# A change to a kernel

A Trainium2 kernel in raw Bass. Each change is traced through the code before it is run; then its result is given, and at the end why.

## The inputs

From the reference program:

~~~python
kernel_name = 'mk_decoder_preln_d1_seqx_r8_6cd3f8'
~~~

The reference program's inputs, by name, type and shape:

~~~text
x: float32 [8, 128, 256]
ctx_2048: float32 [8, 128, 256]
L0_attn_Wq: float32 [256, 256]
L0_attn_bq: float32 [256]
L0_attn_Wk: float32 [256, 64]
L0_attn_bk: float32 [64]
L0_attn_Wv: float32 [256, 64]
L0_attn_bv: float32 [64]
L0_attn_Wo: float32 [256, 256]
L0_attn_bo: float32 [256]
L0_ffn_gate_w: float32 [16, 256]
L0_ffn_sgate_w: float32 [1, 256]
L0_ffn_w13: float32 [16, 352, 256]
L0_ffn_w2: float32 [16, 256, 176]
L0_ffn_shared_gate_up_w: float32 [1408, 256]
L0_ffn_shared_down_w: float32 [256, 704]
~~~

## The kernel

This version passes the check below. Parts that the changes do not touch are left out, as marked.

~~~python
from contextlib import ExitStack
import numpy as np
import concourse.bass as bass
from concourse import mybir
F32 = mybir.dt.float32
F32R = mybir.dt.float32r
BF16 = mybir.dt.bfloat16
U32 = mybir.dt.uint32
U16 = mybir.dt.uint16
I32 = mybir.dt.int32
ALU = mybir.AluOpType
ACT = mybir.ActivationFunctionType
AX = mybir.AxisListType
B, T, D = 8, 128, 256
NH, DH, NG = 16, 16, 4
PAD = 32
BLK = 4
TILES = 4
STK = 64
KC = D // 128
QKV = NH * DH + 2 * NG * DH
ROT = NH * DH + NG * DH
TOPK = 4
NE, HE, HS = 16, 176, 704
SC = -(-HS // 128)
NCO = NE + 1
NG2 = NCO + 1
HALF = 512
NHALF = B * T // HALF
HB = B // NHALF
WROW = KC * 256 + D
GU = 2 * HE
REGION = B * T
# ... lines 34 to 40 stand in the diff
EPS = 1e-5
MASKED = -1e30
# ... lines 43 to 49 stand in the diff
            return ctx.enter_context(nc.sbuf_tensor(name, shape, dt))
        def bank(name, dt=F32):
            return ctx.enter_context(nc.psum_tensor(name, [128, 2048 // mybir.dt.size(dt)], dt))
        def sem(name):
            return ctx.enter_context(nc.semaphore(name))
        base = -(-nc.sbuf_base // 32) * 32
        cursor = [base]
        def place(name, shape, dt=F32):
            n = 1
            for extent in shape[1:]:
                n *= extent
            at = cursor[0]
            cursor[0] = at + -(-n * mybir.dt.size(dt) // 32) * 32
            return nc.alloc_sbuf_tensor_at(name, shape, dt, offset=at)
        ident = place("ident", [128, 128])
        ident_b = place("ident_b", [128, 128], BF16)
        masks = place("masks", [128, 2, BLK * 128], BF16)
        zero_b = place("zero_b", [128, HALF], BF16)
        gate = place("gate", [128, KC, NG2])
        gate_h = place("gate_h", [128, KC, NG2], F32R)
        gate_l = place("gate_l", [128, KC, NG2], F32R)
# ... lines 71 to 81 stand in the diff
        rstd1 = place("rstd1", [128, B + 2])
        stat2 = place("stat2", [128, 2, 6])
        mv2 = place("mv2", [128, 2, 2])
        ve2 = place("ve2", [128, 2])
        rstd2 = place("rstd2", [128, 2])
        neg_max = place("neg_max", [128, TILES, BLK])
        inv = place("inv", [128, NH])
        inv_c = place("inv_c", [128, NH])
        spare = place("spare", [128, 4])
        x = place("x", [128, B + 2, D])
        x2 = place("x2", [128, B, D])
        xn3 = place("xn3", [128, D])
        xth = place("xth", [128, KC, B * T], F32R)
        xtl = place("xtl", [128, KC, B * T], F32R)
        sw_h = place("sw_h", [128, SC, WROW], F32R)
        sw_l = place("sw_l", [128, SC, WROW], F32R)
        top_l = place("top_l", [128, B])
        ex_g = place("ex_g", [128, B])
        ex_g1 = place("ex_g1", [128, B])
        ex_sum = place("ex_sum", [128, B])
        ex_inv = place("ex_inv", [128, B])
        sig = place("sig", [128, B])
        coef = place("coef", [128, B, TOPK])
# ... lines 105 to 111 stand in the diff
        table = place("table", [1, 2 * NBLK], I32)
        shared_at = cursor[0]
        sw_raw = place("sw_raw", [128, WROW])
        cursor[0] = shared_at
        ex = place("ex", [128, B, NE])
        top_v = place("top_v", [128, B, 8])
# ... lines 118 to 124 stand in the diff
        after_experts = cursor[0]
        cursor[0] = experts_at
        yg = place("yg", [128, B, TOPK, D])
        cursor[0] = after_experts
        self_at = cursor[0]
        wqkv = place("wqkv", [128, KC, QKV])
        wo = place("wo", [128, KC, D])
        rope = place("rope", [128, 2, ROT])
        bqkv = place("bqkv", [128, QKV])
        bo = place("bo", [128, D])
        xn1 = place("xn1", [128, D])
        xt1 = place("xt1", [128, KC, 128])
        qkv = place("qkv", [128, QKV])
# ... lines 138 to 146 left out
        attn = place("attn", [128, D])
# ... lines 148 to 157 left out
        ctx_sb = place("ctx_sb", [128, B, D])
        xn2 = place("xn2", [128, D])
        qc_stk = place("qc_stk", [128, NH, STK], F32R)
        ctx_rows = place("ctx_rows", [128, D])
# ... lines 162 to 164 left out
        ktc = place("ktc", [128, 2, BLK, 128], F32R)
        probs = place("probs", [128, TILES, BLK, 128])
        probs_t = place("probs_t", [128, TILES, BLK, 128])
        values_tc = place("values_tc", [128, BLK, 128])
        attn_c = place("attn_c", [128, D])
        after_cross = cursor[0]
        cursor[0] = cross_at
        xb = place("xb", [128, RB, D])
        w2 = place("w2", [128, RB, KC, D])
        xbt = place("xbt", [128, 2, KC, 128])
        sg = place("sg", [128, 2, HE])
        hb = place("hb", [128, 2, D])
        hbt = place("hbt", [128, 2, KC, 128])
        yb = place("yb", [128, RB, D])
# ... lines 179 to 185 stand in the diff
        ps_g, ps_u, ps_y = [pb[5], pb[0]], [pb[4], pb[1]], [pb[3], pb[6]]
# ... lines 187 to 193 stand in the diff
        def ranks_of(i):
            n = LOTS[i].stop - LOTS[i].start
            return ps_w[:, RANKS_AT[i]:RANKS_AT[i] + NE * n].rearrange("p (b e) -> p b e", e=NE)
        x_first = sem("x_first")
        x_rest = sem("x_rest")
        ctx_loaded = sem("ctx_loaded")
        ident_loaded = sem("ident_loaded")
        wqkv_loaded = sem("wqkv_loaded")
        rope_loaded = sem("rope_loaded")
        masks_loaded = sem("masks_loaded")
        wo_loaded = sem("wo_loaded")
        gate_loaded = sem("gate_loaded")
        zeros_ready = sem("zeros_ready")
# ... lines 207 to 257 left out
        qc_psum = sem("qc_psum")
        qtc_ready = sem("qtc_ready")
        x3_ready = sem("x3_ready")
        xn3_ready = sem("xn3_ready")
        xt3_psum = sem("xt3_psum")
        xth_ready = sem("xth_ready")
        xtl_ready = sem("xtl_ready")
        logits_psum = sem("logits_psum")
        route = sem("route")
        shifted_ready = sem("shifted_ready")
        exps_ready = sem("exps_ready")
        mask_ready = sem("mask_ready")
        rank_psum = sem("rank_psum")
# ... lines 271 to 277 stand in the diff
        ends_psum = sem("ends_psum")
        after_ready = sem("after_ready")
        table_psum = sem("table_psum")
        table_ready = sem("table_ready")
        w13_loaded = sem("w13_loaded")
        sw_loaded = sem("sw_loaded")
        swh_ready = sem("swh_ready")
        swl_ready = sem("swl_ready")
        up_psum = sem("up_psum")
        silu_ready = sem("silu_ready")
        hid_ready = sem("hid_ready")
        hidh_ready = sem("hidh_ready")
        hidl_ready = sem("hidl_ready")
        down_done = sem("down_done")
        yt_ready = sem("yt_ready")
        rows_turned = sem("rows_turned")
# ... lines 294 to 300 stand in the diff
        gu_psum = sem("gu_psum")
        sg_ready = sem("sg_ready")
        hb_ready = sem("hb_ready")
        hbt_psum = sem("hbt_psum")
        hbt_ready = sem("hbt_ready")
        yb_psum = sem("yb_psum")
        yb_ready = sem("yb_ready")
        gathered = [sem(f"gathered{b}") for b in range(B)]
        x_out_ready = sem("x_out_ready")
        y_stored = sem("y_stored")
        block = ctx.enter_context(nc.Block())
        SELF, CROSS = 0, 1
        @block.sync
        def _(sp):
            sp.dma_start(x[:, 0:2, :], x_in[0:2].rearrange("b p d -> p b d")).then_inc(x_first, 16)
            sp.dma_start(wqkv[:, :, :], wqkv_in.rearrange("(k p) n -> p k n", p=128)).then_inc(wqkv_loaded, 16)
            sp.dma_start(rope[:, :, :], rope_in).then_inc(rope_loaded, 16)
            sp.dma_start(x[:, 2:B, :], x_in[2:B].rearrange("b p d -> p b d")).then_inc(x_rest, 16)
            sp.dma_start(ctx_sb[:, :, :], ctx_in.rearrange("b p d -> p b d")).then_inc(ctx_loaded, 16)
            sp.dma_start(gate[:, :, :], gate_in.rearrange("(k p) n -> p k n", p=128)).then_inc(gate_loaded, 16)
            sp.dma_start(iota[:, :], iota_in.partition_broadcast(128)).then_inc(gate_loaded, 16)
# ... lines 322 to 327 stand in the diff
                sp.dma_start(w13[:, es, :, :], w13_in[:, es, :, :]).then_inc(w13_loaded, 16)
            for c in range(1, SC):
                sp.wait_ge(swl_ready, c)
# ... lines 331 to 336 stand in the diff
                                     zero_b[:, :].bitcast(F32).unsqueeze(1).broadcast_to([128, REGION // 128, D])
                                     ).then_inc(rows_zeroed, 16)
            def load_rows(n):
                if n >= RB:
# ... lines 341 to 371 stand in the diff
            sp.wait_ge(y_stored, 16 * B)
        @block.gpsimd
        def _(pool):
            pool.memset(zero_b[:, :], 0.0).then_inc(zeros_ready, 1)
            pool.memset(expo[:, :], -0.5).then_inc(pads_ready, 1)
            pool.memset(q_stk[:, :, :].bitcast(F32), 0.0).then_inc(pads_ready, 1)
            pool.memset(k_stk[:, :, :].bitcast(F32), 0.0).then_inc(pads_ready, 1)
            pool.memset(v_pad[:, :, :], 1.0).then_inc(pads_ready, 1)
            pool.wait_ge(pads_ready, 4)
            pool.wait_ge(var1_ready, 1)
            pool.tensor_tensor(rstd1[:, 0:2], ve1[:, 0:2], expo[:, 0:2], ALU.pow).then_inc(rstd1_ready, 1)
            pool.wait_ge(ident_loaded, 16)
            pool.tensor_copy(ident_b[:, :], ident[:, :]).then_inc(ident_b_ready, 1)
            def turn(f):
# ... lines 386 to 389 left out
                pool.tensor_tensor(turned[:, :], qkv[:, 0:ROT], rope[:, 0, :], ALU.mult).then_inc(rope_step, 1)
                pool.tensor_tensor(other[:, :, 0, :], halves[:, :, 1, :], sines[:, :, 0, :], ALU.mult).then_inc(rope_step, 1)
                pool.tensor_tensor(other[:, :, 1, :], halves[:, :, 0, :], sines[:, :, 1, :], ALU.mult).then_inc(rope_step, 1)
# ... lines 393 to 395 left out
                pool.tensor_tensor(qk[:, :], turned[:, :], swapped[:, :], ALU.add).then_inc(qk_ready, 1)
# ... lines 397 to 407 left out
            for b in range(B):
                ins = pool.tensor_tensor(x2[:, b, :], x[:, b, :], bo[:, :], ALU.add)
# ... lines 410 to 416 left out
            def pad_context(c):
                if not isinstance(c, int) or c:
                    pool.wait_ge(values_psum[CROSS], 2 * c)
                pool.tensor_copy(c_pad[:, :, :, 0:DH],
                                 ctx_sb[:, bass.ds(c, 1), :].rearrange("p b (j g d) -> p (b j) g d", j=BLK, g=TILES)
                                 ).then_inc(c_pad_ready, 1)
            def stack_context(c):
                first = isinstance(c, int) and c == 0
                source = ctx_sb[:, bass.ds(c, 1), :]
# ... lines 426 to 429 left out
                pool.tensor_copy(parts[:, :, 0:3:2, :], source.rearrange("p b (h d) -> p (b h) d", h=NH)
                                 .unsqueeze(2).broadcast_to([128, NH, 2, DH])).then_inc(ctx_high, 1)
# ... lines 432 to 436 left out
            def split_shared(c):
                pool.wait_ge(sw_loaded, 16 * c + 16)
                pool.tensor_copy(sw_h[:, bass.ds(c, 1), :].rearrange("p c n -> p (c n)"), sw_raw[:, :]).then_inc(swh_ready, 1)
                pool.wait_ge(swh_ready, c + 1)
                pool.tensor_tensor(sw_l[:, bass.ds(c, 1), :].rearrange("p c n -> p (c n)"), sw_raw[:, :],
                                   sw_h[:, bass.ds(c, 1), :].rearrange("p c n -> p (c n)").bitcast(F32), ALU.subtract
                                   ).then_inc(swl_ready, 1)
            def keep_rows(b):
                pool.wait_ge(xn3_ready, b + 1)
                pool.tensor_copy(x[:, bass.ds(b, 1), :].rearrange("p b d -> p (b d)"), xn3[:, :]).then_inc(xn3_kept, 1)
# ... lines 447 to 457 left out
                if tail_on:
                    keep_rows(t - 2)
                    split_shared(t - 2)
                inverse_deviation(SELF, t)
            iteration(0, False, False)
            iteration(1, True, False)
            with pool.Fori(2, B) as t:
                iteration(t, True, True)
            pad_context(B - 1)
            inverse_deviation(CROSS, B - 2)
            keep_rows(B - 2)
            def scatter(b):
# ... lines 470 to 482 stand in the diff
            inverse_deviation(CROSS, B - 1)
            keep_rows(B - 1)
            for b in range(2, EARLY):
                scatter(b)
            pool.wait_ge(xn3_kept, B)
# ... lines 488 to 498 stand in the diff
            act.dma_start(bqkv[:, :], bqkv_in.partition_broadcast(128)).then_inc(rope_loaded, 16)
            act.dma_start(masks[:, :, :].bitcast(U16), masks_in).then_inc(masks_loaded, 16)
            act.dma_start(bo[:, :], bo_in.partition_broadcast(128)).then_inc(wo_loaded, 16)
            act.dma_start(wo[:, :, :], wo_in.rearrange("(k p) n -> p k n", p=128)).then_inc(wo_loaded, 16)
            def front_a(f):
                act.wait_ge(xt1_psum, f + 1)
                act.activation(xt1[:, :, :], ps_w[:, 0:KC * 128].rearrange("p (k n) -> p k n", k=KC), ACT.Copy
                               ).then_inc(xt1_ready, 1)
            def front_c(f, u):
                act.wait_ge(q_psum, 2 * f + u + 1)
                act.activation(qt[:, u, :, :], ps_q[:, :].rearrange("p (j n) -> p j n", j=BLK), ACT.Copy, scale=SCALE
                               ).then_inc(qt_ready, 1)
# ... lines 511 to 537 left out
            def take_xth(b, source):
                act.wait_ge(xt3_psum, b + 1)
                act.activation(xth[:, :, bass.ds(b * T, T)],
# ... lines 541 to 637 left out
            for n in range(NBLK):
                if n + 1 < NBLK:
                    block_gate(n + 1)
                take_hidden_t(n)
                if n + 2 < NBLK:
# ... lines 643 to 650 left out
        def _(dve):
            def one(ap, i):
                return ap[:, bass.ds(i, 1), :].rearrange("p b d -> p (b d)")
            links = [0]
            def link(ins):
                links[0] += 1
                ins.then_inc(chain1, 1)
                dve.wait_ge(chain1, links[0])
            def first_norms(bs):
# ... lines 660 to 666 left out
                dve.tensor_scalar(ve1[:, bs], mv1[:, bs, 1], EPS, None, ALU.add).then_inc(var1_ready, 1)
            def front_n(f):
                if not isinstance(f, int) or f:
                    dve.wait_ge(xt1_psum, f)
                dve.tensor_scalar(xn1[:, :], one(x, f), mv1[:, bass.ds(f, 1), 0], rstd1[:, bass.ds(f, 1)], ALU.subtract, ALU.mult).then_inc(xn1_ready, 1)
            def front_r(f):
                dve.wait_ge(qkv_psum, f + 1)
                dve.tensor_tensor(qkv[:, :], ps_w[:, 0:QKV], bqkv[:, :], ALU.add).then_inc(qkv_ready, 1)
# ... lines 675 to 679 left out
            def front_p(f):
                queries, keys, q_parts, k_parts = stacks()
                dve.wait_ge(qk_ready, f + 1)
                dve.tensor_copy(q_parts[:, :, 0:2, :], queries.unsqueeze(2).broadcast_to([128, NH, 2, DH])
                                ).then_inc(qk_high, 1)
                dve.tensor_copy(k_parts[:, :, 0:3:2, :], keys.unsqueeze(2).broadcast_to([128, NG, 2, DH])
# ... lines 686 to 701 left out
            def row_max(kind, b, u):
                for g in (2 * u, 2 * u + 1):
                    dve.wait_ge(scores_psum[kind], 4 * b + g + 1)
                    dve.tensor_reduce(neg_max[:, g, :], ps_s[g].rearrange("p (j n) -> p j n", j=BLK), AX.X, ALU.max,
# ... lines 706 to 710 left out
            def normalise(kind, b, inverse, result):
# ... lines 712 to 715 left out
                if kind == SELF:
                    heads = heads.rearrange("p (j g) c -> p j g c", j=BLK)
                    dve.tensor_tensor(result[:, :].rearrange("p (g j d) -> p j g d", g=NG, j=BLK), heads[:, :, :, 0:DH],
                                      inverse[:, :].rearrange("p (j g) -> p j g", j=BLK).unsqueeze(3).broadcast_to([128, BLK, NG, DH]),
                                      ALU.mult).then_inc(attn_ready[kind], 1)
                else:
                    dve.tensor_tensor(result[:, :].rearrange("p (h d) -> p h d", h=NH), heads[:, :, 0:DH],
                                      inverse[:, :].unsqueeze(2).broadcast_to([128, NH, DH]), ALU.mult
# ... lines 724 to 726 left out
            def statistics(kind, b):
# ... lines 728 to 735 left out
                dve.tensor_scalar(ve2[:, kind:kind + 1], mv2[:, kind, 1:2], EPS, None, ALU.add
                                  ).then_inc(ve_ready[kind], 1)
            def cross_rows(b):
                normalise(CROSS, b, inv_c, attn_c)
                dve.wait_ge(attn_ready[CROSS], b + 1)
                dve.tensor_tensor(one(x2, b), attn_c[:, :], one(x2, b), ALU.add).then_inc(x3_ready, 1)
            def third_norm(b):
                dve.wait_ge(rstd_ready[CROSS], b + 1)
                dve.tensor_scalar(xn3[:, :], one(x2, b), mv2[:, CROSS, 0:1], rstd2[:, CROSS:CROSS + 1],
                                  ALU.subtract, ALU.mult).then_inc(xn3_ready, 1)
            def second_norm(b):
                dve.wait_ge(rstd_ready[SELF], b + 1)
                dve.tensor_scalar(xn2[:, :], one(x2, b), mv2[:, SELF, 0:1], rstd2[:, SELF:SELF + 1],
                                  ALU.subtract, ALU.mult).then_inc(xn2_ready, 1)
            def stack_queries(b):
# ... lines 751 to 753 left out
                dve.tensor_copy(parts[:, :, 0:2, :], queries.unsqueeze(2).broadcast_to([128, NH, 2, DH])
# ... lines 755 to 758 left out
            def take_xtl(b, source):
                dve.wait_ge(xth_ready, b + 1)
                cols = bass.ds(b * T, T)
                dve.tensor_tensor(xtl[:, :, cols], source[:, 0:KC * 128].rearrange("p (k n) -> p k n", k=KC),
                                  xth[:, :, cols].bitcast(F32), ALU.subtract).then_inc(xtl_ready, 1)
            def iteration(t, cross_on, tail_on):
# ... lines 765 to 803 left out
                dve.tensor_tensor(one(x2, t), ps_w[:, 0:D], one(x2, t), ALU.add).then_inc(x2_ready, 1)
                statistics(SELF, t)
                if isinstance(t, int):
                    dve.wait_ge(rstd1_ready, 2)
                front_n(t + 2)
            dve.wait_ge(x_first, 16)
            first_norms(slice(0, 2))
            dve.wait_ge(rstd1_ready, 1)
            front_n(0)
            dve.wait_ge(rope_loaded, 32)
            front_r(0)
            dve.wait_ge(pads_ready, 4)
            front_p(0)
            front_l(0)
            front_v(0)
            front_k(0)
# ... lines 820 to 826 stand in the diff
                              ).then_inc(gate_l_ready, 1)
            iteration(1, True, False)
            dve.wait_ge(rstd1_ready, 3)
            with dve.Fori(2, B) as t:
                iteration(t, True, True)
            def over(ap, n):
                return ap.unsqueeze(2).broadcast_to([128, ap.shape[1], n])
            def route_shift(i):
                bs = LOTS[i]
                dve.wait_ge(logits_psum, i + 1)
                link(dve.tensor_reduce(top_l[:, bs], logits_of(i)[:, :, 0:NE], AX.X, ALU.max))
                dve.tensor_tensor(ex[:, bs, :], logits_of(i)[:, :, 0:NE], over(top_l[:, bs], NE), ALU.subtract
                                  ).then_inc(shifted_ready, 1)
            def route_top(i):
                bs = LOTS[i]
                dve.wait_ge(exps_ready, 2 * i + 2)
                dve.tensor_scalar(ex_g1[:, bs], ex_g[:, bs], 1.0, None, ALU.add).then_inc(chain1, 1)
                dve.tensor_reduce(ex_sum[:, bs], ex[:, bs, :], AX.X, ALU.add).then_inc(chain1, 1)
# ... lines 845 to 855 left out
                link(dve.tensor_copy(top_f[:, bs, :], top_i[:, bs, :]))
            def route_pick(i):
                bs = LOTS[i]
                nb = bs.stop - bs.start
                dve.tensor_tensor(coef[:, bs, :], top_v[:, bs, 0:TOPK], over(ex_inv[:, bs], TOPK), ALU.mult).then_inc(chain1, 1)
                links[0] += 1
                link(dve.tensor_tensor(picked[:, 0:nb, :, :], iota[:, :].unsqueeze(1).unsqueeze(1).broadcast_to([128, nb, TOPK, NE]),
                                       top_f[:, bs, 0:TOPK].unsqueeze(3).broadcast_to([128, nb, TOPK, NE]), ALU.is_equal))
                dve.tensor_reduce(mask[:, bs, :], picked[:, 0:nb, :, :].rearrange("p b k e -> p b e k"), AX.X, ALU.max
                                  ).then_inc(mask_ready, 1)
            def route_slots(i):
                bs = LOTS[i]
                nb = bs.stop - bs.start
                dve.wait_ge(rank_psum, i + 1)
                link(dve.tensor_tensor(picked[:, 0:nb, :, :], picked[:, 0:nb, :, :],
                                       ranks_of(i).unsqueeze(2).broadcast_to([128, nb, TOPK, NE]), ALU.mult))
                link(dve.tensor_reduce(slot_s[:, bs, :], picked[:, 0:nb, :, :], AX.X, ALU.add))
                dve.scalar_tensor_tensor(slots[:, TOPK * bs.start:TOPK * bs.stop].rearrange("p (b k) -> p b k", k=TOPK),
# ... lines 874 to 885 stand in the diff
                dve.wait_ge(ends_psum, 1)
                dve.tensor_scalar(after[:, :], upto[:, NE + 2:NE + 2 + NBLK], ps_t[0:NE, COUNTS_AT + 2:COUNTS_AT + 3], None,
                                  ALU.is_ge).then_inc(after_ready, 1)
            def block_table():
                dve.wait_ge(table_psum, 1)
                link(dve.tensor_tensor(table_f[:, :], ps_t[0:1, TABLE_AT:TABLE_AT + 2 * NBLK],
# ... lines 892 to 908 stand in the diff
                if n >= 2:
                    dve.wait_ge(hidh_ready, n - 1)
                    dve.wait_ge(hidl_ready, n - 1)
                dve.tensor_tensor(hid[:, n % 2, :], silu[:, n % 2, :], ps_u[n % 2][:, :], ALU.mult).then_inc(hid_ready, 1)
            def low_hidden(n):
                dve.wait_ge(hidh_ready, n + 1)
                dve.tensor_tensor(hid_l[:, n % 2, :], hid[:, n % 2, :], hid_h[:, n % 2, :].bitcast(F32), ALU.subtract
                                  ).then_inc(hidl_ready, 1)
            def finish(half):
                dve.wait_ge(down_done, (half + 1) * SC)
                dve.tensor_copy(y_t[:, 1, :], ps_y[1][:, :]).then_inc(yt_ready, 1)
            def add_shared(half, pair):
                m = 2 * half + pair
                dve.wait_ge(rows_turned, m + 1)
                for i in range(2):
                    b = 2 * m + i
                    ins = dve.scalar_tensor_tensor(x2[:, b, :], ps_rows[pair][:, D * i:D * i + D], sig[:, b:b + 1], x2[:, b, :],
                                                   ALU.mult, ALU.add)
# ... lines 927 to 962 left out
            low_hidden(5)
            block_table()
            dve.wait_ge(x3_ready, B)
            dve.memset(hb[:, :, HE:D], 0.0).then_inc(hb_padded, 1)
            finish(0)
            for pair in range(2):
                add_shared(0, pair)
            def block_hidden(n):
                dve.wait_ge(sg_ready, n + 1)
                if n >= 2:
                    dve.wait_ge(hbt_psum, n - 1)
                dve.tensor_tensor(hb[:, n % 2, 0:HE], sg[:, n % 2, :], ps_gu[n % 2][:, HE:GU], ALU.mult).then_inc(hb_ready, 1)
# ... lines 975 to 994 stand in the diff
                    if k == TOPK - 1 and b < HB:
                        ins.then_inc(x_out_ready, 1)
                    else:
                        link(ins)
            dve.wait_ge(rows_added, HB)
            gated(SC)
            for n in range(SC, 2 * SC):
                if n + 1 < 2 * SC:
                    gated(n + 1)
                low_hidden(n)
                combine(n - SC)
            finish(1)
            combine(6)
            combine(7)
            for pair in range(2):
                m = 2 + pair
                dve.wait_ge(rows_turned, m + 1)
                for i in range(2):
                    b = 2 * m + i
                    dve.scalar_tensor_tensor(x2[:, b, :], ps_rows[pair][:, D * i:D * i + D], sig[:, b:b + 1], x2[:, b, :],
                                             ALU.mult, ALU.add).then_inc(x_out_ready, 1)
        @block.tensor
        def _(pe):
# ... lines 1018 to 1087 left out
            def project(b):
                pe.wait_ge(attn_t_ready, b + 1)
                pe.wait_ge(kt_ready, b + 2)
                for k in range(KC):
                    ins = pe.matmul(ps_w[:, 0:D], attn_t[:, k, :], wo[:, k, :], start=k == 0, stop=k == KC - 1)
# ... lines 1093 to 1177 left out
            def logits(i):
# ... lines 1179 to 1181 left out
                for b in range(bs.start, bs.stop):
                    at = LOGITS_AT[i] + NG2 * (b - bs.start)
                    cols = slice(T * b, T * b + T)
# ... lines 1185 to 1188 left out
            def ranks(i):
# ... lines 1190 to 1193 left out
                at = RANKS_AT[i]
                pe.matmul(ps_w[:, at:at + NE * nb], tri[:, 0, :], mask[:, bs, :].rearrange("p b e -> p (b e)"),
                          start=True, stop=bs.stop == 1)
                for b in range(bs.stop - 1):
                    later = max(b + 1, bs.start)
                    n = bs.stop - later
                    ins = pe.matmul(ps_w[:, at + NE * (later - bs.start):at + NE * nb].rearrange("p (b e) -> p b e", e=NE),
                                    tri[:, 1, :], mask[:, b, :].unsqueeze(1).broadcast_to([128, n, NE]),
                                    start=False, stop=b == bs.stop - 2)
                ins.then_inc(rank_psum, 1)
            def count_experts():
                for b in range(B):
                    ins = pe.matmul(ps_t[0:NE, COUNTS_AT:COUNTS_AT + 1], mask[:, b, :], tri[:, 1, 0:1],
# ... lines 1207 to 1215 stand in the diff
                pe.wait_ge(after_ready, 1)
                pe.matmul(ps_t[0:1, TABLE_AT:TABLE_AT + NBLK], upto[:, NE:NE + 1], after[:, :], start=True, stop=True)
                pe.matmul(ps_t[0:1, TABLE_AT + NBLK:TABLE_AT + 2 * NBLK], counts[:, 1:2], after[:, :], start=True, stop=True
                          ).then_inc(table_psum, 1)
            def rows_of(n):
                half, c = divmod(n, SC)
                cols = slice(half * HALF, (half + 1) * HALF)
                pe.wait_ge(swl_ready, c + 1)
                for part in range(2):
                    if n >= 2:
                        pe.wait_ge([silu_ready, hid_ready][part], n - 1)
                    weights = [slice(256 * k + 128 * part, 256 * k + 128 * part + 128) for k in range(KC)]
                    three([ps_g, ps_u][part][n % 2][:, :],
                          [(sw_h[:, c, weights[k]], xth[:, k, cols]) for k in range(KC)],
                          [(sw_l[:, c, weights[k]], xtl[:, k, cols]) for k in range(KC)], True, True).then_inc(up_psum, 1)
            def keep_clock(n):
                for _ in range(n):
                    pe.matmul(ps_s[0], zero_b[:, 0:128], zero_b[:, :], start=True, stop=True)
# ... lines 1234 to 1261 left out
            def turn_rows(half, pair):
                m = 2 * half + pair
                pe.wait_ge(yt_ready, 2 * half + 2)
                for i in range(2):
                    for k in range(KC):
                        at = T * (2 * pair + i)
                        ins = pe.transpose(ps_rows[pair][:, D * i + 128 * k:D * i + 128 * k + 128], y_t[:, k, at:at + T],
# ... lines 1269 to 1292 left out
            pe.wait_ge(attn_ready[CROSS], B)
            down(0)
            third_norm(B - 1, ps_w)
            rows_of(3)
            down(1)
            logits(1)
            rows_of(4)
            down(2)
            ranks(1)
            count_experts()
            rows_of(5)
            down(3)
            block_ends()
# ... lines 1306 to 1317 stand in the diff
                    ins = pe.transpose(ps_xt[n % 2][:, 128 * k:128 * k + 128], xb[:, n % RB, 128 * k:128 * k + 128], ident[:, :])
                ins.then_inc(xbt_psum, 1)
            def block_up(n):
                pe.wait_ge(xbt_ready, n + 1)
                if n >= 2:
                    pe.wait_ge(hb_ready, n - 1)
                e = experts[n]
                for k in range(KC):
                    ins = pe.matmul(ps_gu[n % 2][:, 0:GU], xbt[:, n % 2, k, :],
                                    w13[:, bass.ds(e, 1), k, :].rearrange("p e n -> p (e n)"), start=k == 0, stop=k == KC - 1)
                ins.then_inc(gu_psum, 1)
            def turn_hidden(n):
                pe.wait_ge(hb_ready, n + 1)
# ... lines 1331 to 1335 left out
            def block_down(n):
                pe.wait_ge(hbt_ready, n + 1)
                pe.wait_ge(w2_loaded[n % RB], 16 * (n // RB + 1))
                if n >= 2:
                    pe.wait_ge(yb_ready, n - 1)
                for k in range(KC):
                    ins = pe.matmul(ps_yb[n % 2][:, 0:D], hbt[:, n % 2, k, :], w2[:, n % RB, k, :], start=k == 0, stop=k == KC - 1)
# ... lines 1343 to 1350 left out
            for n in range(NBLK):
                if n + 1 < NBLK:
                    block_up(n + 1)
                turn_hidden(n)
                if n + 2 < NBLK:
# ... lines 1356 to 1358 left out
            block_down(NBLK - 1)
            pe.wait_ge(xbt_ready, NBLK)
            pe.wait_ge(hb_ready, NBLK)
            rows_of(SC)
            pe.wait_ge(hbt_ready, NBLK)
# ... lines 1364 to 1367 left out
            pe.wait_ge(yb_ready, NBLK)
            for pair in range(2):
                turn_rows(1, pair)
def bf16_bits(table):
    return (table.astype(np.float32).view(np.uint32) >> 16).astype(np.uint16)
def lay_out(inputs):
    a = {k: np.asarray(v) for k, v in inputs.items()}
    f = np.float32
    got = {"x_in": a["x"], "ctx_in": a["ctx_2048"]}
    heads = np.arange(NH).reshape(2, 2, BLK).transpose(0, 2, 1).reshape(-1)
    columns = (heads[:, None] * DH + np.arange(DH)).reshape(-1)
    got["wqkv_in"] = np.concatenate([a["L0_attn_Wq"][:, columns], a["L0_attn_Wk"], a["L0_attn_Wv"]], axis=1)
    got["bqkv_in"] = np.concatenate([a["L0_attn_bq"][columns], a["L0_attn_bk"], a["L0_attn_bv"]])
    got["wo_in"] = a["L0_attn_Wo"]
    got["bo_in"] = a["L0_attn_bo"]
    half = DH // 2
    freq = (1.0 / f(10000.0) ** (np.arange(half, dtype=f) * f(2.0) / f(DH))).astype(f)
    angle = (np.arange(T, dtype=f)[:, None] * freq[None, :]).astype(f)
    cos, sin = np.cos(angle).astype(f), np.sin(angle).astype(f)
    heads = ROT // DH
    got["rope_in"] = np.stack([np.tile(np.concatenate([cos, cos], 1), (1, heads)),
                               np.tile(np.concatenate([-sin, sin], 1), (1, heads))], axis=1).astype(f)
    i, j = np.arange(T)[:, None], np.arange(T)[None, :]
    seen = [(i >= j) & ((j >= i - 64) | (j < 4)), i >= j]
    got["masks_in"] = np.stack([np.tile(np.where(s, 0.0, MASKED), (1, BLK)) for s in seen], axis=1)
    got["masks_in"] = bf16_bits(got["masks_in"])
    got["gate_in"] = np.concatenate([a["L0_ffn_gate_w"], a["L0_ffn_sgate_w"], np.zeros((1, D), f)]).T
    w13, w2 = a["L0_ffn_w13"], a["L0_ffn_w2"]
    got["w13_in"] = w13.transpose(0, 2, 1).reshape(NE, KC, 128, GU).transpose(2, 0, 1, 3)
    none = np.zeros((NE, KC * 128 - HE, D), f)
    got["w2_in"] = np.concatenate([w2.transpose(0, 2, 1), none], axis=1).reshape(NE, KC, 128, D).transpose(0, 2, 1, 3)
    none = np.zeros((SC * 128 - HS, D), f)
    shared = a["L0_ffn_shared_gate_up_w"]
    g = np.concatenate([shared[:HS], none])
    u = np.concatenate([shared[HS:], none])
    d = np.concatenate([a["L0_ffn_shared_down_w"].T, none])
    gu = np.stack([g.reshape(SC, 128, KC, 128), u.reshape(SC, 128, KC, 128)], axis=1)
    gu = gu.transpose(0, 4, 3, 1, 2).reshape(SC, 128, KC * 256)
    got["shared_in"] = np.concatenate([gu, d.reshape(SC, 128, D)], axis=2)
# ... lines 1407 to 1414 stand in the diff
def kernel(**inputs):
    import concourse.bacc as bacc
    from concourse.bass_utils import run_bass_kernel_spmd
    arrays = lay_out(inputs)
    nc = bacc.Bacc("TRN2", target_bir_lowering=False, num_devices=1)
    args = {k: nc.dram_tensor(f"{k}_dram", v.shape, mybir.dt.from_np(v.dtype), kind="ExternalInput").ap()
            for k, v in arrays.items()}
    out = nc.dram_tensor("out_dram", (B, T, D), F32, kind="ExternalOutput").ap()
    decoder_layer(nc, out=out, **args)
    r = run_bass_kernel_spmd(nc, [{f"{k}_dram": v for k, v in arrays.items()}], core_ids=[0])
    return r.results[0]["out_dram"]
~~~

## The check

Each version is built for the chip and then run in the instruction-level simulator with its race detector on. The run must end, and the outputs must be finite and agree with the reference within bounds. A version can fail by a data race, a semaphore race, a deadlock, NaN or inf, wrong values, a read of memory that it has not written, or a refusal by the build. The simulator fills memory that was never written with NaN and refuses most reads of bytes that still belong to an earlier tile.

## Change 1, to the kernel above

~~~diff
--- before.py
+++ after.py
@@ -34,7 +34,7 @@
 NBLK = (B * T * TOPK + NE * 127) // 128
 RB = 4
 EMPTY = NE * REGION
-NROW = NBLK * 128
+PICKS = B * T * TOPK
 NZERO = 4
 EARLY = B - 2
 SCALE = DH ** -0.5
@@ -43,7 +43,7 @@
 LATER = (slice(2, 4), slice(4, B))
 WARM = (13, 3, 22, 3)
 def decoder_layer(nc, x_in, ctx_in, wqkv_in, bqkv_in, wo_in, bo_in, rope_in, masks_in, gate_in,
-                  w13_in, w2_in, shared_in, ident_in, iota_in, tri_in, upto_in, table_in, out):
+                  w13_in, w2_in, shared_in, ident_in, iota_in, tri_in, upto_in, table_in, picks_in, dump_in, out):
     ctx = ExitStack()
     with ctx:
         def sb(name, shape, dt=F32):
@@ -71,11 +71,10 @@
         iota = place("iota", [128, NE])
         expo = place("expo", [128, B])
         tri = place("tri", [128, 2, 128], BF16)
-        upto = place("upto", [NE, 2 * NE + 2 + NBLK])
+        upto = place("upto", [NE, NE + 2 + NBLK])
         ends = place("ends", [1, 2, 2, NBLK])
-        starts = place("starts", [128, NE])
-        begins = place("begins", [128, B, TOPK])
-        places = place("places", [128, B * TOPK], U32)
+        picks = place("picks", [128, B * TOPK], U32)
+        ids = place("ids", [128, NBLK], U32)
         stat1 = place("stat1", [128, B, 6])
         mv1 = place("mv1", [128, B + 2, 2])
         ve1 = place("ve1", [128, B])
@@ -105,7 +104,6 @@
         mask = place("mask", [128, B, NE], BF16)
         slots = place("slots", [128, B * TOPK], U32)
         counts = place("counts", [NE, 4])
-        blocks = place("blocks", [NE, 128])
         counts_i = place("counts_i", [NE, 2], I32)
         after = place("after", [NE, NBLK])
         table_f = place("table_f", [1, 2 * NBLK])
@@ -118,7 +116,7 @@
         top_i = place("top_i", [128, B, 8], U32)
         top_f = place("top_f", [128, B, 8])
         slot_s = place("slot_s", [128, B, TOPK])
-        picked = place("picked", [128, B, TOPK, NE])
+        picked = place("picked", [128, EARLY, TOPK, NE])
         cursor[0] = max(cursor[0], shared_at + WROW * 4)
         experts_at = cursor[0]
         w13 = place("w13", [128, NE, KC, GU])
@@ -179,7 +177,8 @@
         cursor[0] = max(cursor[0], after_cross)
         sb("slab", [128, (cursor[0] - base) // 4])
         x_slots = nc.dram_tensor("x_slots", [EMPTY + 128, D], F32)
-        y_slots = nc.dram_tensor("y_slots", [NROW, D], F32)
+        x_ids = nc.dram_tensor("x_ids", [EMPTY + 128, 1], U32)
+        y_picks = nc.dram_tensor("y_picks", [PICKS + 128, D], F32)
         pb = [bank(f"bank{i}") for i in range(8)]
         ps_s = [pb[g][:, :] for g in range(TILES)]
         ps_x, ps_q, ps_o, ps_w = pb[4], pb[5], pb[6], pb[7]
@@ -187,7 +186,7 @@
         ps_xt, ps_gu, ps_ht, ps_yb = [pb[4], pb[5]], [pb[0], pb[1]], [pb[3], pb[6]], [pb[2], pb[7]]
         ps_rows, ps_t = [pb[7], pb[2]], pb[2]
         LOTS = (slice(0, EARLY), slice(EARLY, B))
-        LOGITS_AT, RANKS_AT, COUNTS_AT, TABLE_AT, STARTS_AT = (0, 256), (112, 296), 0, 16, 128
+        LOGITS_AT, RANKS_AT, COUNTS_AT, TABLE_AT = (0, 256), (112, 296), 0, 16
         def logits_of(i):
             n = LOTS[i].stop - LOTS[i].start
             return ps_w[:, LOGITS_AT[i]:LOGITS_AT[i] + NG2 * n].rearrange("p (b e) -> p b e", e=NG2)
@@ -271,7 +270,6 @@
         slots_ready = sem("slots_ready")
         xn3_kept = sem("xn3_kept")
         scattered = sem("scattered")
-        places_ready = sem("places_ready")
         rows_zeroed = sem("rows_zeroed")
         counts_psum = sem("counts_psum")
         counts_ready = sem("counts_ready")
@@ -294,7 +292,7 @@
         rows_added = sem("rows_added")
         xb_loaded = [sem(f"xb_loaded{r}") for r in range(RB)]
         w2_loaded = [sem(f"w2_loaded{r}") for r in range(RB)]
-        yb_stored = [sem(f"yb_stored{r}") for r in range(RB)]
+        yb_placed = [sem(f"yb_placed{r}") for r in range(RB)]
         hb_padded = sem("hb_padded")
         xbt_psum = sem("xbt_psum")
         xbt_ready = sem("xbt_ready")
@@ -322,6 +320,7 @@
             sp.dma_start(tri[:, :, :].bitcast(U16), tri_in).then_inc(gate_loaded, 16)
             sp.dma_start(upto[:, :], upto_in).then_inc(gate_loaded, 16)
             sp.dma_start(ends[:, :, :, :], table_in).then_inc(gate_loaded, 16)
+            sp.dma_start(picks[:, :], picks_in).then_inc(gate_loaded, 16)
             sp.dma_start(sw_raw[:, :], shared_in[0]).then_inc(sw_loaded, 16)
             for i in range(4):
                 es = slice(4 * i, 4 * i + 4)
@@ -331,6 +330,8 @@
                 sp.dma_start(sw_raw[:, :], shared_in[c]).then_inc(sw_loaded, 16)
                 if c == 1:
                     sp.dma_start(x_slots[EMPTY:EMPTY + 128, :], zero_b[:, :].bitcast(F32)).then_inc(rows_zeroed, 16)
+                    sp.dma_start(x_ids[:, :].rearrange("(p r) o -> p (r o)", p=128),
+                                 dump_in.rearrange("(p r) o -> p (r o)", p=128)).then_inc(rows_zeroed, 16)
                 for e in range(NZERO * (c - 1), NZERO * c):
                     if e < NE:
                         sp.dma_start(x_slots[REGION * e:REGION * e + REGION, :].rearrange("(p r) d -> p r d", p=128),
@@ -341,31 +342,30 @@
                     sp.wait_ge(xbt_psum, n - RB + 1)
                 row = sp.value_load(table[0:1, NBLK + n:NBLK + n + 1], min_val=0, max_val=EMPTY)
                 sp.dma_start(xb[:, n % RB, :], x_slots[bass.ds(row, 128), :]).then_inc(xb_loaded[n % RB], 16)
+                sp.dma_start(ids[:, n:n + 1], x_ids[bass.ds(row, 128), :]).then_inc(xb_loaded[n % RB], 16)
             def load_down(n):
                 if n >= RB:
                     sp.wait_ge(yb_psum, n - RB + 1)
                 e = sp.value_load(table[0:1, n:n + 1], min_val=0, max_val=NE - 1)
                 sp.dma_start(w2[:, n % RB, :, :].rearrange("p k d -> p (k d)"),
                              w2_in[bass.ds(e, 1)].rearrange("e p k d -> p (e k d)")).then_inc(w2_loaded[n % RB], 16)
-            def store_rows(n):
-                sp.wait_ge(yb_ready, n + 1)
-                sp.dma_start(y_slots[128 * n:128 * n + 128, :], yb[:, n % RB, :]).then_inc(yb_stored[n % RB], 16)
             sp.wait_ge(x3_ready, B)
-            sp.wait_ge(table_ready, 2)
+            sp.wait_ge(table_ready, 1)
             for n in range(RB - 1):
                 load_down(n)
-            sp.wait_ge(scattered, 16 * TOPK * B)
+            sp.wait_ge(scattered, 32 * TOPK * B)
             for n in range(RB + 1):
                 load_rows(n)
             for n in range(NBLK):
                 if n + RB + 1 < NBLK:
                     load_rows(n + RB + 1)
-                if n >= 2:
-                    store_rows(n - 2)
                 if n + RB - 1 < NBLK:
                     load_down(n + RB - 1)
-            store_rows(NBLK - 2)
-            store_rows(NBLK - 1)
+            for r in range(RB):
+                sp.wait_ge(yb_placed[r], 16 * len(range(r, NBLK, RB)))
+            for b in range(B):
+                sp.dma_start(yg[:, b, :, :], y_picks[T * TOPK * b:T * TOPK * (b + 1), :].rearrange("(p k) d -> p k d", k=TOPK)
+                             ).then_inc(gathered[b], 16)
             for b in range(B):
                 sp.wait_ge(x_out_ready, b + 1)
                 sp.dma_start(out[b], x2[:, b, :]).then_inc(y_stored, 16)
@@ -470,13 +470,16 @@
                 for k in range(TOPK):
                     pool.indirect_dma_start(x_slots[:, :], bass.IndirectOffsetOnAxis(slots[:, TOPK * b + k:TOPK * b + k + 1], 0),
                                             x[:, b, :], None).then_inc(scattered, 16)
-            def gather(b):
                 for k in range(TOPK):
-                    pool.indirect_dma_start(yg[:, b, k, :], None, y_slots[:, :],
-                                            bass.IndirectOffsetOnAxis(places[:, TOPK * b + k:TOPK * b + k + 1], 0)
-                                            ).then_inc(gathered[b], 16)
+                    pool.indirect_dma_start(x_ids[:, :], bass.IndirectOffsetOnAxis(slots[:, TOPK * b + k:TOPK * b + k + 1], 0),
+                                            picks[:, TOPK * b + k:TOPK * b + k + 1], None).then_inc(scattered, 16)
+            def place_rows(n):
+                pool.wait_ge(yb_ready, n + 1)
+                pool.indirect_dma_start(y_picks[:, :], bass.IndirectOffsetOnAxis(ids[:, n:n + 1], 0),
+                                        yb[:, n % RB, :], None).then_inc(yb_placed[n % RB], 16)
             pool.wait_ge(xn3_kept, B - 1)
-            pool.wait_ge(rows_zeroed, 16 * (NE + 1))
+            pool.wait_ge(rows_zeroed, 16 * (NE + 2))
+            pool.wait_ge(gate_loaded, 96)
             pool.wait_ge(slots_ready, 1)
             for b in range(2):
                 scatter(b)
@@ -488,11 +491,8 @@
             pool.wait_ge(slots_ready, 2)
             for b in range(EARLY, B):
                 scatter(b)
-            pool.wait_ge(places_ready, 1)
-            for r in range(RB):
-                pool.wait_ge(yb_stored[r], 16 * len(range(r, NBLK, RB)))
-            for b in range(B):
-                gather(b)
+            for n in range(NBLK):
+                place_rows(n)
         @block.scalar
         def _(act):
             act.dma_start(ident[:, :], ident_in).then_inc(ident_loaded, 16)
@@ -820,7 +820,7 @@
             front_n(1)
             iteration(0, False, False)
             dve.wait_ge(pads_ready, 10)
-            dve.wait_ge(gate_loaded, 80)
+            dve.wait_ge(gate_loaded, 96)
             dve.tensor_copy(gate_h[:, :, :], gate[:, :, :]).then_inc(gate_h_ready, 1)
             dve.wait_ge(gate_h_ready, 1)
             dve.tensor_tensor(gate_l[:, :, :], gate[:, :, :], gate_h[:, :, :].bitcast(F32), ALU.subtract
@@ -874,12 +874,11 @@
                                          top_f[:, bs, 0:TOPK], float(REGION), slot_s[:, bs, :], ALU.mult, ALU.add
                                          ).then_inc(slots_ready, 1)
             def block_counts():
-                dve.wait_ge(gate_loaded, 80)
+                dve.wait_ge(gate_loaded, 96)
                 dve.wait_ge(counts_psum, 1)
                 link(dve.tensor_scalar(counts_i[:, 0:1], ps_t[0:NE, COUNTS_AT:COUNTS_AT + 1], 127.0, None, ALU.add))
                 link(dve.tensor_scalar(counts_i[:, 1:2], counts_i[:, 0:1], 7, None, ALU.arith_shift_right))
                 link(dve.tensor_copy(counts[:, 0:1], counts_i[:, 1:2]))
-                dve.tensor_copy(blocks[:, :], counts[:, 0:1].broadcast_to([NE, 128])).then_inc(counts_ready, 1)
                 dve.tensor_scalar(counts[:, 1:2], counts[:, 0:1], -128.0, float(REGION), ALU.mult, ALU.add
                                   ).then_inc(counts_ready, 1)
             def blocks_after():
@@ -892,17 +891,6 @@
                                        ends[:, 0, :, :].rearrange("p s n -> p (s n)"), ALU.add))
                 dve.tensor_tensor(table[:, :], table_f[:, :], ends[:, 1, :, :].rearrange("p s n -> p (s n)"), ALU.min
                                   ).then_inc(table_ready, 1)
-                dve.tensor_scalar(starts[:, :], ps_t[:, STARTS_AT:STARTS_AT + NE], 128.0, None, ALU.mult
-                                  ).then_inc(table_ready, 1)
-            def find_places():
-                every = [128, B, TOPK, NE]
-                link(dve.tensor_tensor(picked[:, :, :, :], iota[:, :].unsqueeze(1).unsqueeze(1).broadcast_to(every),
-                                       top_f[:, :, 0:TOPK].unsqueeze(3).broadcast_to(every), ALU.is_equal))
-                link(dve.tensor_tensor(picked[:, :, :, :], picked[:, :, :, :],
-                                       starts[:, :].unsqueeze(1).unsqueeze(1).broadcast_to(every), ALU.mult))
-                link(dve.tensor_reduce(begins[:, :, :], picked[:, :, :, :], AX.X, ALU.add))
-                dve.tensor_tensor(places[:, :].rearrange("p (b k) -> p b k", k=TOPK), begins[:, :, :], slot_s[:, :, :], ALU.add
-                                  ).then_inc(places_ready, 1)
             def gated(n):
                 dve.wait_ge(silu_ready, n + 1)
                 dve.wait_ge(up_psum, 2 * n + 2)
@@ -975,20 +963,18 @@
             def take_block(n):
                 dve.wait_ge(yb_psum, n + 1)
                 if n >= RB:
-                    dve.wait_ge(yb_stored[n % RB], 16 * (n // RB))
+                    dve.wait_ge(yb_placed[n % RB], 16 * (n // RB))
                 dve.tensor_copy(yb[:, n % RB, :], ps_yb[n % 2][:, 0:D]).then_inc(yb_ready, 1)
-            dve.wait_ge(table_ready, 2)
+            dve.wait_ge(table_ready, 1)
             block_hidden(0)
             for n in range(NBLK):
                 if n + 1 < NBLK:
                     block_hidden(n + 1)
-                if n == RB:
-                    find_places()
                 if n >= 1:
                     take_block(n - 1)
             take_block(NBLK - 1)
             def combine(b):
-                dve.wait_ge(gathered[b], 16 * TOPK)
+                dve.wait_ge(gathered[b], 16)
                 for k in range(TOPK):
                     ins = dve.scalar_tensor_tensor(x2[:, b, :], yg[:, b, k, :], coef[:, b, k:k + 1], x2[:, b, :],
                                                    ALU.mult, ALU.add)
@@ -1207,9 +1193,7 @@
                                     start=b == 0, stop=b == B - 1)
                 ins.then_inc(counts_psum, 1)
             def block_ends():
-                pe.wait_ge(counts_ready, 2)
-                pe.matmul(ps_t[:, STARTS_AT:STARTS_AT + NE], blocks[:, :], upto[:, NE + 2 + NBLK:2 * NE + 2 + NBLK],
-                          start=True, stop=True)
+                pe.wait_ge(counts_ready, 1)
                 pe.matmul(ps_t[0:NE, COUNTS_AT + 2:COUNTS_AT + 3], upto[:, 0:NE], counts[:, 0:1], start=True, stop=True
                           ).then_inc(ends_psum, 1)
             def block_table():
@@ -1306,12 +1290,12 @@
             down(4)
             block_table()
             down(5)
-            pe.wait_ge(table_ready, 2)
+            pe.wait_ge(table_ready, 1)
             for pair in range(2):
                 turn_rows(0, pair)
             experts = [pe.value_load(table[0:1, n:n + 1], min_val=0, max_val=NE - 1) for n in range(NBLK)]
             def turn_block(n):
-                pe.wait_ge(xb_loaded[n % RB], 16 * (n // RB + 1))
+                pe.wait_ge(xb_loaded[n % RB], 32 * (n // RB + 1))
                 if n >= 2:
                     pe.wait_ge(xbt_ready, n - 1)
                 for k in range(KC):
@@ -1407,8 +1391,11 @@
     got["tri_in"] = bf16_bits(np.stack([i.T > i, np.ones((T, T))], axis=0).transpose(1, 0, 2).astype(f))
     n = np.arange(NBLK, dtype=f)
     e = np.arange(NE)
-    got["upto_in"] = np.concatenate([e[:, None] <= e[None, :], np.ones((NE, 2)), np.tile(n, (NE, 1)), e[:, None] < e[None, :]], axis=1).astype(f)
+    got["upto_in"] = np.concatenate([e[:, None] <= e[None, :], np.ones((NE, 2)), np.tile(n, (NE, 1))], axis=1).astype(f)
     got["table_in"] = np.stack([np.stack([0 * n, 128 * n]), np.stack([0 * n + NE - 1, 0 * n + EMPTY])])[None].astype(f)
+    pick = np.arange(B * T * TOPK, dtype=np.uint32).reshape(B, T, TOPK)
+    got["picks_in"] = pick.transpose(1, 0, 2).reshape(T, B * TOPK)
+    got["dump_in"] = (PICKS + np.arange(EMPTY + 128) % 128).astype(np.uint32)[:, None]
     got["ident_in"] = np.eye(128, dtype=f)
     got["iota_in"] = np.arange(NE, dtype=f)
     return {k: np.ascontiguousarray(v) for k, v in got.items()}
~~~

### Trace

1. Hunks in order.
 - `NROW` becomes `PICKS` = 4096; `picks_in` and `dump_in` are added.
 - `upto` narrows to 65 columns (NBLK = 6128//128 = 47). `starts`, `begins`, `places` and `blocks` go. `picks` [128,32] and `ids` [128,47] come. `picked` shrinks to 6 batches.
 - DRAM: `x_ids` [16512,1] and `y_picks` [4224,256] come; `y_slots` goes.
 - Semaphores: `places_ready` goes; `yb_stored` becomes `yb_placed`; `STARTS_AT` goes.
 - SP: loads `picks`, fills `x_ids`, loads `ids` per block, stops storing blocks, and loads `yg` with plain DMAs.
 - Pool: scatters ids beside rows; `place_rows(n)` replaces `gather`.
 - DVE: `gate_loaded` 96, one `counts_ready`, one `table_ready`, no `find_places`, `combine` waits 16.
 - PE: `counts_ready` 1, no starts matmul, `table_ready` 1, `xb_loaded` 32 per round.
 - Host: new tables.

2. Space. Removed are 64+128+128+512 bytes and 64 of `upto`; added are 128+192. The slab shrinks there. After `shared_at`: ex 512, top_v, top_i and top_f 768, slot_s 128, picked 6*4*16*4 = 1536, total 2944. `sw_raw` takes 768*4 = 3072. `cursor[0] = max(cursor[0], shared_at + WROW * 4)` keeps `w13` clear of both. `picked[:, 0:nb]` has nb 6 or 2, and the eight-batch user `find_places` is gone.

3. `gate_loaded`. Increments are gate, iota, tri, upto, ends, picks: 6*16 = 96. Both printed DVE waits and the new Pool wait use 96, the full total. Waits in left-out lines cannot be seen.

4. `rows_zeroed`. c=1 issues the EMPTY block and the dump fill; e runs 0..15 over c=1..4. Total 18*16 = 16*(NE+2), matching the Pool wait. The fill shape is 16512/128 = 129 per partition on both sides, U32 to U32. Every id scatter follows that wait, so the fill cannot overwrite a pick.

5. `scattered`. Each b issues 4 row scatters and 4 id scatters: 8*8*16 = 1024 = 32*4*8. SP waits the full count before any `x_slots` or `x_ids` load. The slots are `e*1024 + rank`, unique, so scatters hit disjoint rows. `picks` is covered by Pool's 96 wait, and `slots` by `slots_ready`.

6. Counting chain. `counts[:, 0:1]` is linked; then `counts[:, 1:2]` carries the only `counts_ready` increment. PE waits 1, so both columns are complete before `block_ends` and before `block_table` reads `counts[:, 1:2]`. `upto[:, NE+2:NE+2+NBLK]` ends at 65, its exact width. `blocks` had no reader besides the removed matmul.
 `table` is written with `table_ready` 1; SP, PE and DVE wait 1. DVE's only remaining read of bank `ps_t` for the table is in linked instructions before it, so `turn_rows` into pb[2] stays behind it.

7. `xb_loaded[r]`. n=0: xb and ids add 32, PE waits 32. n=4: `load_rows(4)` first waits `xbt_psum` 1, which follows PE's wait on 32; PE then waits 64. n=46: r=2, 46//4+1 = 12, so 384 after 12 loads of 32. No increment of a later round can fill an earlier wait.

8. Who orders `ids[:, n]` before Pool reads it? PE waits 32*(n//4+1), covering both DMAs, and the result travels through xbt, gu, hb, yb_psum and `yb_ready` n+1, on which `place_rows(n)` waits. The chain is transitive. Each column is written once, so there is no reuse.

9. `yb` reuse. `take_block(4)` waits `yb_placed[0]` 16, the completion of `place_rows(0)`. n=46 waits `yb_placed[2]` 16*11 = 176, the increments of n=2..42. Then `yb_ready` lets Pool scatter. A later scatter of one r cannot be issued before that wait, so the semaphore has one DMA in flight.

10. Is there a cycle? Pool scatters all of x, then places in block order. SP in trip n waits `xbt_psum` n+2 and `yb_psum` n, as before; it no longer waits `yb_ready`. DVE waits Pool four blocks back, and Pool waits only DVE. SP's wait for all `yb_placed` comes after every load was issued. `combine` is preceded by DVE's last `take_block`, so nothing waits backwards.

11. Values. `picks[t, 4b+k]` = 512b + 4t + k. SP reads `y_picks[512*b:512*(b+1)]` as `(p k) d`, so row 4t+k lands in `yg[t, b, k]`, paired with `coef[:, b, k]`. Each routed row lies in a visited block, because per-expert blocks are ceil(count/128) and the sum is at most 47. All 4096 rows are therefore written before `gathered`. Padding rows carry ids 4096..4223, inside 4224, and are never read. Padding rows of x are zero or x-less EMPTY rows, also written.

12. `yg` over `w13`. SP waits all `yb_placed` totals (12,12,12,11 scatters). These follow `yb_ready` 47, hence PE's last `block_down`, hence every `block_up`, as matmuls complete in order. The overlay is safe. One DMA per b gives 16, and `combine` waits 16.

13. Duplicates inside one scatter. The Trainium skill's DMA page warns that indices must be unique within one DMA. A block is 128 consecutive rows and the dump id is `index % 128`, so padding ids differ, and picks are unique. This closes.

14. Duplicates between scatters. Tail blocks all have row EMPTY, so `place_rows(45)` and `place_rows(46)` both write 4096..4223. Only `yb_ready` separates them, and `yb_placed` orders only n with n+4. The DMA page says nothing orders DMAs on the same queue. These are therefore unordered writes to the same DRAM bytes. No reader exists, so values are unaffected. Would the detector report it? The rows are chosen by run-time ids. The earlier `x_slots` scatters name the whole tensor in their access pattern, are mutually unordered and pass; a detector that goes by the pattern, or orders one queue's DMAs, accepts these too. A detector that resolves exact rows would separate the disjoint earlier scatters and flag these. The printed lines do not decide this.

15. Forecast. Counts, values, reuse and space all close. The riskiest access is `place_rows` into the shared dump rows. Data correctness is closed by `gathered` reading only rows below 4096 after all `yb_placed` waits, while a reported write-write race stays possible. A pass is the more likely result, with a data race as the main alternative.

Verdict before the run: it passes the check (chance of passing: 69 in 100).

### Result

The version failed with a data race.

~~~text
RaceCondition: Single-core race (core 0)
WRITE(y_picks) without proper synchronization with prior op WRITE(y_picks) that updates yb_placed2 to 16, but this WRITE only waited on yb_placed2 >= 0. Both are SDMA packets (numbered per (queue, engine) ring, over the whole run, in the order their producers registered them): prior is packet #66 on SWDGE queue 0 (qPoolDynamic) engine 13; current is packet #68 on SWDGE queue 0 (qPoolDynamic) engine 13: same ring (engine 13), but no packet from #66 up to (not including) #68 carries DMB or WB, and a bit on the later packet itself orders nothing before it. Remedy: DMB or WB on the earlier packet  [cut]
Prior Instruction I-2141 :  PL DMACopy out=[dt.float32@y_picks_set:[[256, 4224], [1, 256]]] in=[dt.float32@yb_147_set+512:[[1024, 128], [1, 256]], dt.uint32@ids_62_set+2:[[47, 128], [1, 1]], R[Pool_last_index_2139]] queue=qPoolDynamic mode=Copy oob_is_err=True cce_op=AluOpType.bypass single_packet=False ant_dge_precooked=False  update:S[yb_placed2]+=16
Current Instruction I-2149 :  PL DMACopy out=[dt.float32@y_picks_set:[[256, 4224], [1, 256]]] in=[dt.float32@yb_147_set:[[1024, 128], [1, 256]], dt.uint32@ids_62_set+4:[[47, 128], [1, 1]], R[Pool_last_index_2147]] queue=qPoolDynamic mode=Copy oob_is_err=True cce_op=AluOpType.bypass single_packet=False ant_dge_precooked=False  update:S[yb_placed0]+=16
~~~

## Trying a fix

Step 14 found it: the message's y_picks writes are `place_rows(2)` (yb+512, yb_placed2) and `place_rows(4)` (yb+0, yb_placed0), likely sharing dump rows as partly filled blocks, not only tails. `place_rows` must wait for its predecessor's completion; `index % 128` ids recur, and tail blocks reload identical ones.

~~~diff
--- before.py
+++ after.py
@@ -475,4 +475,6 @@
                                             picks[:, TOPK * b + k:TOPK * b + k + 1], None).then_inc(scattered, 16)
             def place_rows(n):
+                if n >= 1:
+                    pool.wait_ge(yb_placed[(n - 1) % RB], 16 * ((n - 1) // RB + 1))
                 pool.wait_ge(yb_ready, n + 1)
                 pool.indirect_dma_start(y_picks[:, :], bass.IndirectOffsetOnAxis(ids[:, n:n + 1], 0),
~~~

`place_rows(4)` now waits `yb_placed[3]` at 16, and `place_rows(3)` had waited `yb_placed[2]` at 16, so every earlier scatter has landed before the next is issued. The last wait, at n=46, is `yb_placed[1]` at 192, after 12 scatters. Pool waits only on its own earlier DMAs, so no cycle arises; counts and space are unchanged. The remaining risk is a fault in the later `yg` loads, which the first report may have hidden. Chance of passing: 88 in 100.

The patched version passed the check.

The run confirms that waiting for the preceding scatter removes the reported race, and no second fault showed; the patched version was not run on a chip. The patch cures the fault but adds more order than needed: scatters to disjoint rows also wait, so `place_rows` gives up all overlap between its scatters. The alternative place is the tables: `dump_in` with separate dump rows per expert, and separate rows for the tail blocks that `table_in` clamps to `EMPTY`.

## Why change 1 failed

The deciding rule is that overlapping DMA writes need a wait for the earlier one's completion even on one ring; it comes from the message and from the Trainium skill's DMA page. Before the change, `store_rows` wrote `y_slots[128 * n:128 * n + 128, :]`, disjoint for each n, so these writes needed no order among themselves.

On a chip the outputs would survive (not run): the final loads read only rows below 4096, real picks are unique, and dump bytes are never read. The checker alone objects.

The trace in hindsight. Step 14 found the unordered shared dump rows, but limited them to the tail: "`place_rows(45)` and `place_rows(46)` both write 4096..4223". Partly filled last blocks of different experts use the same ids, so the conflict can arise early. The 4096 picks need at least 32 blocks, so blocks 2 and 4 of the message hold picks and are not tail blocks. The step's "`yb_placed` orders only n with n+4" is too narrow: DVE's waits in `take_block` put `place_rows(n)` before every scatter from n+4 on, so only scatters fewer than four blocks apart lack order, as 2 and 4 do. Its "nothing orders DMAs on the same queue" is too broad: within one ring a later packet's write does come after an earlier packet's read, but two writes are not ordered. Step 13 had the deciding formula, `index % 128`, and tested it only within one scatter.

Step 14 then left open whether the detector resolves rows and let a pass win. Its claim that a detector going by the pattern accepts these scatters was false: such a detector would have flagged the earlier whole-tensor scatters, which pass. The passing kernel's mutually unordered `x_slots` scatters show that it either resolves rows or orders one queue. The second reading contradicts the DMA rule the same step cites, so a race was the better forecast; the message, which reports two packets of one ring, rules that reading out. That no reader exists settles the values and does not settle a write-write check.

The patched version keeps the shared dump rows and supplies the missing order in `place_rows`, which agrees with this reading.

To carry over. When contiguous stores become scatters through ids with a shared dump area, list every block that holds padding, not only the empty tail. Check that any two scatters without a completion wait between them have disjoint targets, even if no one reads those rows.
